# A change to a kernel

A Trainium2 kernel in raw Bass. Each change is traced through the code before it is run; then its result is given, and at the end why.

## The inputs

From the reference program:

~~~python
kernel_name = 'mk_recurrent_d2_jaxref_r8_50f9f7'
~~~

The reference program's inputs, by name, type and shape:

~~~text
L0_attn_x: float32 [8, 256, 256]
L0_attn_W_qkv: float32 [256, 768]
L0_attn_W_o: float32 [256, 256]
L0_ffn_W1: float32 [1024, 256]
L0_ffn_W2: float32 [256, 1024]
L0_ffn_W3: float32 [1024, 256]
L1_attn_wq: float32 [2048, 256]
L1_attn_wk: float32 [2048, 256]
L1_attn_wv: float32 [2048, 256]
L1_attn_wo: float32 [256, 2048]
L1_attn_q_norm_w: float32 [128]
L1_attn_k_norm_w: float32 [128]
L1_attn_rope_cos: float32 [256, 64]
L1_attn_rope_sin: float32 [256, 64]
L1_ffn_gate_w: float32 [16, 256]
L1_ffn_gate_b: float32 [16]
L1_ffn_w1_shared: float32 [256, 176]
L1_ffn_w2_shared: float32 [176, 256]
L1_ffn_w3_shared: float32 [256, 176]
L1_ffn_w1_routed: float32 [16, 256, 176]
L1_ffn_w2_routed: float32 [16, 176, 256]
L1_ffn_w3_routed: float32 [16, 256, 176]
~~~

## The kernel

This version passes the check below. Parts that the changes do not touch are left out, as marked.

~~~python
import concourse.bass as bass
from concourse import mybir
from contextlib import ExitStack
F32 = mybir.dt.float32
F32R = mybir.dt.float32r
BF16 = mybir.dt.bfloat16
ALU = mybir.AluOpType
ACT = mybir.ActivationFunctionType
AX = mybir.AxisListType
P = 128
NB, T, D = 8, 256, 256
# ... lines 12 to 20 stand in the diff
NU = H1 // 2
CAP = 50.0
NE, TOPK, HE = 16, 4, 176
NR = NE * HE // P
NC = NR + 2
# ... lines 26 to 32 stand in the diff
            return ctx.enter_context(nc.semaphore(name))
        def sb(name, shape, dt=F32, stack=ctx):
            return stack.enter_context(nc.sbuf_tensor(name, shape, dt))
        banks = [ctx.enter_context(nc.psum_tensor(f"bank{i}", [P, 512], F32)) for i in range(2)]
        trio = ctx.enter_context(nc.psum_tensor("trio", [P, 3, 512], F32))
        more = ctx.enter_context(nc.psum_tensor("more", [P, 3, 512], F32))
        xs_all = sb("x_all", [P, NT, D])
        probT = sb("probT", [P, NB * T], F32R)
        ident = sb("ident", [P, P])
        raw = sb("raw", [P, 2, 2048])
        qk_scale = sb("qk_scale", [P, H1])
        tri_mul = sb("tri_mul", [P, P])
        half_pow = sb("half_pow", [P, 8])
# ... lines 46 to 52 stand in the diff
        w2_a = sa("w2_a", [P, NJ * D])
# ... lines 54 to 66 stand in the diff
        pT0 = sa("pT0", [P, 3, GH, P])
        rden0 = sa("rden0", [P, NG, TT, GH])
        y0 = sa("y0", [P, TT, D])
        th0, hid = sa("th0", [P, 2, T]), sa("hid", [P, 2, T])
        hid_h, hid_l = sa("hid_h", [P, 4, T], F32R), sa("hid_l", [P, 4, T], F32R)
        wvo_h, wvo_l = sa("wvo_h", [P, 1280], F32R), sa("wvo_l", [P, 1280], F32R)
        gate_bias, before = sa("gate_bias", [P, NE]), sa("before", [P, NE, NE])
        st1, mv1, ve1, rs1 = sa("st1", [P, TT, 6]), sa("mv1", [P, TT, 2]), sa("ve1", [P, TT]), sa("rs1", [P, TT])
        waited = sa("waited", [P, 1])
# ... lines 76 to 113 left out
        x0_loaded, x_loaded, consts_loaded = sem("x0_loaded"), sem("x_loaded"), sem("consts_loaded")
        ident_loaded, w2_loaded = sem("ident_loaded"), sem("w2_loaded")
        raw_loaded = [sem("raw_loaded0"), sem("raw_loaded1")]
        out_stored = sem("out_stored")
        consts_made, rope_made, pow_made = sem("consts_made"), sem("rope_made"), sem("pow_made")
        wa_hi, wa_lo = sem("wa_hi"), sem("wa_lo")
        fw_step, fw_hi, fw_lo, fw_done, w2_hi, w2_lo = (sem(n) for n in (
            "fw_step", "fw_hi", "fw_lo", "fw_done", "w2_hi", "w2_lo"))
        xT0_ps, qk0_ps, v0_ps, s0_ps, pT0_ps, y0_ps, yT0_ps, o0_ps, up_ps, down_ps = (sem(n) for n in (
            "xT0_ps", "qk0_ps", "v0_ps", "s0_ps", "pT0_ps", "y0_ps", "yT0_ps", "o0_ps", "up_ps", "down_ps"))
        xT1_ps, lgT_ps, lg_ps, probT_ps = (sem(n) for n in ("xT1_ps", "lgT_ps", "lg_ps", "probT_ps"))
        xT0h_sb, v0_sb, exp0, pT0_sb, yT0h_sb, s0_sb, th0_sb, hidh_sb = (sem(n) for n in (
# ... lines 126 to 138 stand in the diff
        qk1_ps, v1_ps, qT1_ps, kT1_ps, s1_ps, y1_ps, yT1_ps, o1_ps = (sem(n) for n in (
            "qk1_ps", "v1_ps", "qT1_ps", "kT1_ps", "s1_ps", "y1_ps", "yT1_ps", "o1_ps"))
        xs_sb, sq_sb, v1_sb, qT1_sb, tanh1, exp1, yT1h_sb, bw_hi = (sem(n) for n in (
            "xs_sb", "sq_sb", "v1_sb", "qT1_sb", "tanh1", "exp1", "yT1h_sb", "bw_hi"))
        ssq_sb, msq_sb, rstd_sb, qn_sb, masked1 = (sem(n) for n in ("ssq_sb", "msq_sb", "rstd_sb", "qn_sb", "masked1"))
        kT1_sb, rden1_sb, y1_sb, yT1l_sb, acc1, bw_lo, v1_ones = (sem(n) for n in (
            "kT1_sb", "rden1_sb", "y1_sb", "yT1l_sb", "acc1", "bw_lo", "v1_ones"))
        up1_ps, gate_ps, prob_ps, down1_ps, gT_ps = (sem(n) for n in ("up1_ps", "gate_ps", "prob_ps", "down1_ps", "gT_ps"))
        h3_sb, u_sb, th1_sb, wu_sb, z1_sb, z1h_sb, z1l_sb, acc_sb = (sem(n) for n in (
# ... lines 148 to 154 stand in the diff
            eng.wait_ge(s, value)
# ... lines 156 to 175 stand in the diff
            sp.dma_start(cosT_sb[:], rope_cosT).then_inc(consts_loaded, 16)
            sp.dma_start(sinT_sb[:], rope_sinT).then_inc(consts_loaded, 16)
            sp.dma_start(xs_all[:, TT:NT // 2, :],
                         x[1:NB // 2].rearrange("b (t p) d -> p (b t) d", p=P)).then_inc(x_loaded, 16)
            sp.wait_ge(wa_hi, 1)
            sp.wait_ge(wa_lo, 1)
            sp.dma_start(raw[:, 0, :], pack_w1).then_inc(raw_loaded[0], 16)
            sp.wait_ge(wa_hi, 2)
            sp.wait_ge(wa_lo, 2)
            sp.dma_start(raw[:, 1, :], pack_w3).then_inc(raw_loaded[1], 16)
# ... lines 186 to 188 left out
            sp.wait_ge(wa_hi, 4)
            sp.wait_ge(wa_lo, 4)
            sp.wait_ge(fw_lo, 1)
            for n in range(2):
                sp.dma_start(raw[:, (A_LOADS + n) % 2, :], pack_attn[n]).then_inc(raw_loaded[(A_LOADS + n) % 2], 16)
            def store_norm(b):
                sp.wait_ge(xT1l_sb, b + 1)
                for s, part in enumerate((xT1h_c, xT1l_c)):
                    sp.dma_start(xT1_dram[s, bass.ds(b, 1)].rearrange("a p n -> p (a n)"),
                                 part[:].bitcast(F32).rearrange("p k t -> p (k t)")).then_inc(xT1_stored, 16)
            def load_norm(b):
                sp.wait_ge(xT1_stored, 32 * (b + 1) if b == NB - 1 else 32 * (NB - 1))
# ... lines 201 to 222 left out
            with sp.Fori(0, C_PAIRS // 2 - 1) as w:
                for n in range(2):
# ... lines 225 to 228 left out
                    sp.dma_start(raw[:, half, 0:1792],
                                 pack_moe[bass.ds(2 * w + n + 2, 1)].rearrange("a p n -> p (a n)"))\
                      .then_inc(raw_loaded[half], 16)
# ... lines 232 to 235 left out
            sp.wait_ge(out_stored, 16 * (NT // 2))
        @block.tensor
        def _(pe):
            def bank(n):
                return banks[n % 2]
            def three(o, wh, wl, mh, ml, first, last):
                pe.matmul(o, wh, mh, start=first, stop=False)
                pe.matmul(o, wl, mh, start=False, stop=False)
                return pe.matmul(o, wh, ml, start=False, stop=last)
# ... lines 245 to 251 left out
            def up(b, j):
                n = UP_BANK[j]
                o = banks[n][:, :].rearrange("p (g t) -> p g t", g=2)
                for g, (wh, wl) in enumerate(((w1_h, w1_l), (w3_h, w3_l))):
                    for k in range(KD):
                        last = three(o[:, g, :], wh[:, k, j * P:(j + 1) * P], wl[:, k, j * P:(j + 1) * P],
# ... lines 258 to 276 stand in the diff
                for i in blocks:
                    n = 3 * g + i
                    after(pe, pT0_sb, 12 * b + n - 1)
                    o = more[:, n % 2, :].rearrange("p (h q) -> p h q", h=GH)
                    for h in range(GH):
# ... lines 282 to 295 left out
            def down(b, j):
                pe.wait_ge(hidl_sb, 8 * b + j + 1)
                o = more[:, 2, :].rearrange("p (t d) -> p t d", t=TT)
                for t in range(TT):
                    c = slice(t * P, (t + 1) * P)
                    pe.matmul(o[:, t, :], hid_h[:, j % 4, c], w2_h[:, j, :], start=(j == 0 and t == 0), stop=False,
                              skip_group_check=True)
                    pe.matmul(o[:, t, :], hid_l[:, j % 4, c], w2_h[:, j, :], start=False, stop=False, skip_group_check=True)
                    last = pe.matmul(o[:, t, :], hid_h[:, j % 4, c], w2_l[:, j, :], start=False, stop=j == NJ - 1,
                                     skip_group_check=True)
# ... lines 306 to 313 left out
            def logits_T(b, n=0):
                pe.wait_ge(xT1l_sb, b + 1)
# ... lines 316 to 337 left out
            def project_out(b):
# ... lines 339 to 341 left out
                for tt in range(TT):
                    for k in range(KD):
                        c = slice(tt * P, (tt + 1) * P)
                        pe.matmul(o[:, tt, :], yT0h[:, k, c], wo[0][:, k, :], start=k == 0, stop=False)
# ... lines 346 to 357 stand in the diff
                o = banks[0][:, :].rearrange("p (t d) -> p t d", t=TT)
                wv = [w[:, 0:512].rearrange("p (k d) -> p k d", k=KD) for w in (wvo_h, wvo_l)]
                for tt in range(TT):
                    for k in range(KD):
                        c = slice(tt * P, (tt + 1) * P)
                        pe.matmul(o[:, tt, :], xT0h[:, k, c], wv[0][:, k, :], start=k == 0, stop=False)
                        pe.matmul(o[:, tt, :], xT0l[:, k, c], wv[0][:, k, :], start=False, stop=False)
                        last = pe.matmul(o[:, tt, :], xT0h[:, k, c], wv[1][:, k, :], start=False, stop=k == KD - 1)
                last.then_inc(v0_ps, 1)
            def batch(b, first, final):
                t = b - 1
                pe.wait_ge(xT0l_sb, b + 1)
                if first:
                    pe.wait_ge(wa_lo, 1)
# ... lines 372 to 393 stand in the diff
                pe.wait_ge(hid_sb, 8 * b + 1)
                up(b, 2)
                scores(b, 1)
                probs_T(b, 0, (0, 1))
                pe.wait_ge(hid_sb, 8 * b + 2)
# ... lines 399 to 401 left out
                pe.wait_ge(hid_sb, 8 * b + 3)
                up(b, 3)
                if first:
                    pe.wait_ge(fw_lo, 1)
                    pe.wait_ge(hid_sb, 4)
# ... lines 407 to 419 left out
                pe.wait_ge(hid_sb, 8 * b + 4)
# ... lines 421 to 673 left out
                        last = pe.transpose(o[:, t, k * P:(k + 1) * P], g_o[:, k, c:c + P], ident[:])
                last.then_inc(gT_ps, 1)
# ... lines 676 to 690 stand in the diff
                    for h in range(GH):
                        c = slice(h * P, (h + 1) * P)
                        if t == 0:
                            o, i = pex[:, 0, h, :], trio[:, 0, c]
                        else:
                            o, i = pex[:, 1:3, h, :], trio[:, 1:3, c]
# ... lines 697 to 705 left out
            def gate_tanh(b, j):
# ... lines 707 to 709 left out
                act.activation(th0[:, j % 2, :], banks[n][:, 0:T], ACT.Tanh, scale=0.5).then_inc(th0_sb, 1)
            def hidden_hi(b, j):
                act.wait_ge(hid_sb, 8 * b + j + 1)
                after(act, down_ps, 8 * b + j - 3)
                act.activation(hid_h[:, j % 4, :], hid[:, j % 2, :], ACT.Copy).then_inc(hidh_sb, 1)
# ... lines 715 to 719 left out
            def norm_T1(b, n=0):
# ... lines 721 to 723 left out
                act.activation(xT1h_c[:].rearrange("p k t -> p (k t)"), banks[n][:, :], ACT.Copy).then_inc(xT1h_sb, 1)
            def logits_T(b, n=0):
                act.wait_ge(lgT_ps, b + 1)
                act.activation(lgT[:], banks[n][:, 0:T], ACT.Copy).then_inc(lgT_sb, 1)
            def logits_tanh(b):
                act.wait_ge(lg_ps, b + 1)
                o = banks[1][:, 0:TT * P].rearrange("p (t e) -> p t e", t=TT)
                act.activation(r_th[:], o[:, :, 0:NE], ACT.Tanh, scale=0.5).then_inc(rth_sb, 1)
            def route_T(b, n=0):
                act.wait_ge(probT_ps, b + 1)
                act.activation(probT[:, bass.ds(b * T, T)], banks[n][:, 0:T], ACT.Copy).then_inc(probT_sb, 1)
            def project_out(b):
                act.wait_ge(o0_ps, b + 1)
                after(act, x1_sb, b)
                act.activation(s0[:].rearrange("p t d -> p (t d)"), banks[0][:, :], ACT.Copy).then_inc(s0_sb, 1)
            def ffn_hi(n, w):
                raw_ready(act, n)
                act.activation(w[:].rearrange("p k c -> p (k c)"), raw[:, n % 2, :], ACT.Copy).then_inc(wa_hi, 1)
            def batch(b, first, final):
# ... lines 743 to 756 stand in the diff
                               ACT.Copy).then_inc(v0_sb, 1)
                if first:
                    ffn_hi(3, w3_h)
                gate_tanh(b, 0)
# ... lines 761 to 766 stand in the diff
                if not first:
                    norm_T1(t)
                probs_T(b, 0, (2,))
                exps(b, 1)
                if first:
# ... lines 772 to 777 stand in the diff
                    for i in range(4):
                        act.wait_ge(fw_done, i + 1)
                        act.activation(w2_h[:, 2 * i:2 * i + 2, :].rearrange("p j d -> p (j d)"), banks[i % 2][:, :],
                                       ACT.Copy, scale=0.5 * float(FF) ** -0.5).then_inc(w2_hi, 1)
# ... lines 782 to 803 left out
                    norm_T0(b + 1)
                hidden_hi(b, 7)
# ... lines 806 to 811 stand in the diff
            with act.Fori(1, NB - 1) as b:
# ... lines 813 to 816 left out
            def unit_hi(v, par, q):
                raw_half = (A_LOADS + par) % 2
                if q == 0:
                    act.wait_ge(raw_loaded[raw_half], (v - par) * 8 + 16 * ((A_LOADS + par) // 2 + 1))
                    after(act, o1_ps, NB * (v - 1))
                c = slice(512 * q, 512 * q + 512)
                act.activation(bw_h[:, par, c], raw[:, raw_half, c], ACT.Copy).then_inc(bw_hi, 1)
            def scores_exp(n, i):
# ... lines 825 to 827 left out
                for h in range(2):
                    act.activation(pT1[:, r, h, 0:T], trio[:, 0, h * T:(h + 1) * T], ACT.Tanh,
                                   scale=rstd[:, r, 2 + h:3 + h])
                    last = act.activation(pT1[:, r, h, T:T + P], trio[:, 1, h * P:(h + 1) * P], ACT.Tanh,
                                          scale=rstd[:, r, 6 + h:7 + h])
                last.then_inc(tanh1, 1)
            def step(n, i, first, last_unit, next_unit):
                def live(lag):
                    return not first or i >= lag
                for tt in range(TT):
# ... lines 838 to 840 left out
                    act.activation(xs[:, i % 2, tt, :, :, :].rearrange("p s h e -> p (s h e)"), banks[tt][:, :],
                                   ACT.Copy).then_inc(xs_sb, 1)
# ... lines 843 to 938 left out
        def _(dve):
# ... lines 940 to 945 left out
            def lo(out, full, hi):
                return dve.tensor_tensor(out=out, in0=full, in1=f32(hi), op=ALU.subtract)
# ... lines 948 to 966 left out
            def normalise(b, xn, mv, rs, rs_sem, xn_sem):
                dve.wait_ge(rs_sem, b + 1)
                for t in range(TT):
                    dve.tensor_scalar(out=xn[:, t, :], in0=tile(b, t), scalar1=mv[:, t, 0:1], scalar2=rs[:, t:t + 1],
                                      op0=ALU.subtract, op1=ALU.mult).then_inc(xn_sem, 1)
            stats(0, st0, mv0, ve0, st0_sb, mv0_sb, ve0_sb)
# ... lines 973 to 988 stand in the diff
                                  axis=AX.X, op=ALU.max, negate=True).then_inc(max0, 1)
                dve.tensor_reduce(out=nmax[:, g, 1, :], in_=trio[:, 1:3, :].rearrange("p c (h k) -> p h c k", h=GH),
                                  axis=AX.XY, op=ALU.max, negate=True).then_inc(max0, 1)
            def hidden(b, j):
# ... lines 993 to 995 left out
                dve.scalar_tensor_tensor(out=th0[:, r, :], in0=th0[:, r, :], scalar=1.0, in1=banks[n][:, 0:T],
                                         op0=ALU.add, op1=ALU.mult).then_inc(z0_sb, 1)
                dve.wait_ge(z0_sb, 8 * b + j + 1)
                after(dve, hidl_sb, 8 * b + j - 1)
                dve.tensor_tensor(out=hid[:, r, :], in0=banks[n][:, T:2 * T], in1=th0[:, r, :], op=ALU.mult)\
                   .then_inc(hid_sb, 1)
            def heads_out(b, g):
# ... lines 1003 to 1005 left out
                dve.reciprocal(out=rden0[:, g, :, :], in_=o[:, :, :, E0]).then_inc(rden0_sb, 1)
# ... lines 1007 to 1016 left out
            def gate_s(b):
                dve.wait_ge(gf_sb, b + 1)
                dve.wait_ge(s0_sb, b + 1)
                dve.tensor_tensor(out=gate0[:], in0=gate0[:], in1=s0[:], op=ALU.mult).then_inc(sgf_sb, 1)
            def residual(b):
                dve.wait_ge(sgf_sb, b + 1)
                dve.scalar_tensor_tensor(out=seq(b), in0=gate0[:], scalar=0.5, in1=seq(b), op0=ALU.mult, op1=ALU.add)\
                   .then_inc(x1_sb, 1)
# ... lines 1025 to 1028 left out
            def router(b):
# ... lines 1030 to 1055 left out
                lo(r_split[:, :, NE:2 * NE], r_p[:], r_split[:, :, 0:NE]).then_inc(split_sb, 1)
            def butterfly(k):
# ... lines 1058 to 1064 left out
                dve.tensor_tensor(out=o[:, :, k % 2, :], in0=i[:, :, 0, :], in1=i[:, :, 1, :],
                                  op=(ALU.add, ALU.subtract)[k % 2]).then_inc(fw_step, 1)
            def hadamard_lo():
# ... lines 1068 to 1070 left out
                for i in range(4):
                    dve.wait_ge(w2_hi, i + 1)
                    c = slice(2 * i, 2 * i + 2)
                    dve.scalar_tensor_tensor(out=w2_l[:, c, :].rearrange("p j d -> p (j d)"), in0=banks[i % 2][:, :],
                                             scalar=0.5 * float(FF) ** -0.5,
                                             in1=f32(w2_h[:, c, :]).rearrange("p j d -> p (j d)"),
                                             op0=ALU.mult, op1=ALU.subtract).then_inc(w2_lo, 1)
            def batch(b, first, final):
# ... lines 1079 to 1081 left out
                        butterfly(k)
                def ffn_lo(n, wl, wh):
# ... lines 1084 to 1110 stand in the diff
                hidden(b, 2)
                beside(3, 4)
                maxima(b, 1)
# ... lines 1114 to 1120 stand in the diff
                hidden(b, 4)
                maxima(b, 2)
# ... lines 1123 to 1138 left out
                lo(yT0l[:].rearrange("p k t -> p (k t)"), banks[0][:, :], yT0h[:].rearrange("p k t -> p (k t)"))\
                    .then_inc(yT0l_sb, 1)
            norm_T0(0)
# ... lines 1142 to 1147 stand in the diff
            dve.tensor_copy(hadamard_r[:], hadamard[:])
            dve.tensor_scalar(out=gate_bias[:], in0=gate_bias[:], scalar1=0.5, scalar2=None, op0=ALU.add)\
# ... lines 1150 to 1156 left out
            def unit_lo(v, par, q):
# ... lines 1158 to 1160 left out
                lo(bw_l[:, par, c], raw[:, half, c], bw_h[:, par, c]).then_inc(bw_lo, 1)
            def squares(n, i, tt):
                dve.wait_ge(xs_sb, 2 * n + tt + 1)
                x_qk = xs[:, i % 2, tt, :, :, :].rearrange("p s h e -> p (s h e)")
                dve.tensor_tensor(out=sq[:, tt, :], in0=x_qk, in1=x_qk, op=ALU.mult).then_inc(sq_sb, 1)
                dve.wait_ge(sq_sb, 2 * n + tt + 1)
                dve.tensor_reduce(out=ssq[:, i % 2, tt, :], in_=sq[:, tt, :].rearrange("p (h e) -> p h e", h=4),
                                  axis=AX.X, op=ALU.add).then_inc(ssq_sb, 1)
            def mean_squares(n, i):
                dve.wait_ge(ssq_sb, 2 * n + 2)
                dve.tensor_scalar(out=msq[:, i % 2, :], in0=ssq[:, i % 2, :, :].rearrange("p t h -> p (t h)"),
                                  scalar1=1.0 / E1, scalar2=RMS_EPS, op0=ALU.mult, op1=ALU.add).then_inc(msq_sb, 1)
            def key_T(n, i, unit):
                dve.wait_ge(kT1_ps, n + 1)
                dve.tensor_tensor(out=kT1[:, i % 2, :, :], in0=more[:, 2, :].rearrange("p (h t) -> p h t", h=2),
                                  in1=qk_scale[:, bass.ds(2 * unit, 2)].unsqueeze(2).to_broadcast([P, 2, T]),
                                  op=ALU.mult).then_inc(kT1_sb, 1)
# ... lines 1178 to 1256 left out
            def four_chunks(w, first, final):
                for i in range(16):
# ... lines 1259 to 1281 left out
                    else:
                        dve.wait_ge(wu_sb, m + 1)
                        dve.wait_ge(th1_sb, m + 1)
                        dve.scalar_tensor_tensor(out=z1[:, r, :], in0=th1[:, r, :], scalar=1.0, in1=w_u[:, r, :],
                                                 op0=ALU.add, op1=ALU.mult).then_inc(z1_sb, 1)
# ... lines 1287 to 1295 left out
            for n in range(NBLK):
                dve.wait_ge(tho_sb, n + 1)
                after(dve, gT_ps, 2 * n)
                dve.scalar_tensor_tensor(out=g_o[:], in0=th_o[:], scalar=1.0, in1=acc[:, :, n * BLK:(n + 1) * BLK],
                                         op0=ALU.add, op1=ALU.mult).then_inc(go_sb, 1)
                for b in (2 * n, 2 * n + 1):
                    dve.wait_ge(gT_ps, b + 1)
                    s = s_acc[:, 2 * b:2 * b + 2, :].rearrange("p t d -> p (t d)")
                    dve.tensor_tensor(out=s, in0=banks[b % 2][:, :], in1=s, op=ALU.mult).then_inc(so_sb, 1)
                    dve.wait_ge(so_sb, b + 1)
                    xb = xs_all[:, 2 * b:2 * b + 2, :].rearrange("p t d -> p (t d)")
                    dve.scalar_tensor_tensor(out=xb, in0=s, scalar=0.25, in1=xb, op0=ALU.mult, op1=ALU.add)\
                       .then_inc(o_sb_made, 1)
# ... lines 1309 to 1315 stand in the diff
                pool.wait_ge(ve_sem, b + 1)
                pool.tensor_tensor(out=rs[:], in0=ve[:], in1=half_pow[:, 0:TT], op=ALU.pow).then_inc(rs_sem, 1)
# ... lines 1318 to 1342 stand in the diff
                    hidden_lo(b, j)
                if not final:
                    inverse_root(b + 1, ve0, rs0, ve0_sb, rs0_sb)
                for j in range(5, NJ):
# ... lines 1347 to 1349 left out
            pool.tensor_tensor(out=cosT_sb[:], in0=cosT_sb[:], in1=cosT_sb[:], op=ALU.mult).then_inc(rope_made, 1)
            pool.tensor_tensor(out=sinT_sb[:], in0=sinT_sb[:], in1=sinT_sb[:], op=ALU.mult).then_inc(rope_made, 1)
            pool.wait_ge(rope_made, 2)
            pool.tensor_tensor(out=cosT_sb[:], in0=cosT_sb[:], in1=sinT_sb[:], op=ALU.add).then_inc(rope_made, 1)
            pool.wait_ge(rope_made, 3)
            pool.tensor_tensor(out=cosT_sb[:], in0=cosT_sb[:], in1=col[0], op=ALU.mult).then_inc(rope_made, 1)
            pool.wait_ge(rope_made, 4)
            pool.tensor_tensor(out=cosT_sb[:], in0=cosT_sb[:], in1=col[1], op=ALU.mult).then_inc(rope_made, 1)
            pool.wait_ge(rope_made, 5)
            pool.tensor_scalar(out=qk_scale[:], in0=cosT_sb[:], scalar1=float(E1) ** -0.5 / CAP, scalar2=0.0,
                               op0=ALU.mult, op1=ALU.add).then_inc(rope_made, 1)
# ... lines 1361 to 1376 left out
            def mask(n, i):
                pool.wait_ge(exp1, n + 1)
                p = pT1[:, i % 2, :, :].rearrange("p h (c t) -> p h c t", c=3)[:, :, ::2, :]
                pool.tensor_tensor(out=p, in0=p, in1=tri_mul[:].unsqueeze(1).unsqueeze(1).to_broadcast([P, 2, 2, P]),
                                   op=ALU.mult).then_inc(masked1, 1)
# ... lines 1382 to 1401 left out
def _layouts(x, W_qkv, W_o, W1, W2, W3, wq, wk, wv, wo, gate_w, w1s, w2s, w3s, w1r, w2r, w3r):
    import numpy as np
# ... lines 1404 to 1414 stand in the diff
    attn = []
    for n in range(NU):
        r = slice(2 * E1 * n, 2 * E1 * (n + 1))
        both = np.concatenate([wq[r].T, wk[r].T], 1)
        attn.append(np.concatenate([chunks(both).reshape(P, -1), chunks(np.ascontiguousarray(wv[r].T)).reshape(P, -1),
                                    chunks(np.ascontiguousarray(wo[:, r].T)).reshape(P, -1)], 1))
# ... lines 1421 to 1429 left out
    expert_rows = np.zeros((P, NC * P), f)
    for e in range(NE):
        expert_rows[[e, NE + e], e * HE:(e + 1) * HE] = 1
    moe = []
    for n in range(NC // 2):
# ... lines 1435 to 1441 stand in the diff
                pack_attn=np.stack(attn), pack_moe=np.stack(moe))
def _rotations(rope_cos, rope_sin):
    import numpy as np
    return {n: np.repeat(np.asarray(v)[:H1].T, 2, axis=0) for n, v in (("rope_cosT", rope_cos), ("rope_sinT", rope_sin))}
def _constants():
    import numpy as np
    f = np.float32
    r = np.arange(P)
    hadamard = np.array([[1.0]])
# ... lines 1451 to 1466 stand in the diff
           L1_ffn_gate_w, L1_ffn_gate_b, L1_ffn_w1_shared, L1_ffn_w2_shared, L1_ffn_w3_shared, L1_ffn_w1_routed,
           L1_ffn_w2_routed, L1_ffn_w3_routed):
    import numpy as np
    import concourse.bacc as bacc
    from concourse.bass_utils import run_bass_kernel_spmd
    a = [np.asarray(v) for v in (L0_attn_x, L0_attn_W_qkv, L0_attn_W_o, L0_ffn_W1, L0_ffn_W2, L0_ffn_W3, L1_attn_wq,
# ... lines 1473 to 1484 left out
~~~

## The check

Each version is built for the chip and then run in the instruction-level simulator with its race detector on. The run must end, and the outputs must be finite and agree with the reference within bounds. A version can fail by a data race, a semaphore race, a deadlock, NaN or inf, wrong values, a read of memory that it has not written, or a refusal by the build. The simulator fills memory that was never written with NaN and refuses most reads of bytes that still belong to an earlier tile.

## Change 1, to the kernel above

~~~diff
--- before.py
+++ after.py
@@ -12,9 +12,10 @@
 TT, KD = T // P, D // P
 NT = NB * TT
 H0, E0 = 16, 16
-HP = 32
-NG = H0 * HP // P
-GH = H0 // NG
+GH = 4
+NG = H0 // GH
+GR = GH * E0
+KR = GR + 2
 FF = 1024
 NJ = FF // P
 H1, E1 = 16, 128
@@ -26,7 +27,7 @@
 NBLK, BLK = 4, 512
 LN_EPS, RMS_EPS = 1e-5, 1e-6
 def build(nc, x, pack_qk, pack_vo, pack_w1, pack_w3, pack_w2, pack_attn, pack_moe, gate_b, q_norm, k_norm,
-          rope_cosT, rope_sinT, ident_c, hadamard_c, tri_add_c, tri_mul_c, alibi_q_c, alibi_k_c, before_c, out):
+          rope_cosT, rope_sinT, ident_c, hadamard_c, tri_add_c, tri_mul_c, alibi_q_c, alibi_k_c, head_mask_c, before_c, out):
     ctx = ExitStack()
     with ctx:
         def sem(name):
@@ -46,7 +47,7 @@
         a_stack = ExitStack()
         def sa(name, shape, dt=F32):
             return sb(name, shape, dt, a_stack)
-        wqk_h, wqk_l = sa("wqk_h", [P, 2, KD, 512], F32R), sa("wqk_l", [P, 2, KD, 512], F32R)
+        wqk_h, wqk_l = sa("wqk_h", [P, KD, NG * P], F32R), sa("wqk_l", [P, KD, NG * P], F32R)
         w1_h, w1_l = sa("w1_h", [P, KD, FF], F32R), sa("w1_l", [P, KD, FF], F32R)
         w3_h, w3_l = sa("w3_h", [P, KD, FF], F32R), sa("w3_l", [P, KD, FF], F32R)
         w2_h, w2_l = sa("w2_h", [P, NJ, D], F32R), sa("w2_l", [P, NJ, D], F32R)
@@ -54,13 +55,14 @@
         hadamard, hadamard_r = sa("hadamard", [P, P]), sa("hadamard_r", [P, P], F32R)
         ident_b, tri_add = sa("ident_b", [P, P], BF16), sa("tri_add", [P, GH, P], BF16)
         tri_add32 = sa("tri_add32", [P, P])
-        alibi_q, alibi_k = sa("alibi_q", [P, NG]), sa("alibi_k", [P, T])
+        head_mask = sa("head_mask", [P, GH])
         cosT_sb, sinT_sb, norm_w = sa("cosT_sb", [P, H1]), sa("sinT_sb", [P, H1]), sa("norm_w", [P, 2])
         st0, mv0, ve0, rs0 = sa("st0", [P, TT, 6]), sa("mv0", [P, TT, 2]), sa("ve0", [P, TT]), sa("rs0", [P, TT])
         xn0 = sa("xn0", [P, TT, D])
         xT0h, xT0l = sa("xT0h", [P, KD, T], F32R), sa("xT0l", [P, KD, T], F32R)
-        qT0, kT0 = sa("qT0", [P, 2, T]), sa("kT0", [P, NG, T])
-        qz0 = sa("qz0", [P, NG, GH, T])
+        qT0h, qT0l = sa("qT0h", [P, NG, T], F32R), sa("qT0l", [P, NG, T], F32R)
+        kT0, kz0 = sa("kT0", [P, 2, T]), sa("kz0", [P, GH, T])
+        kz0h, kz0l = sa("kz0h", [P, 2, GH, T], F32R), sa("kz0l", [P, 2, GH, T], F32R)
         v0 = sa("v0", [P, TT, H0, E0 + 1])
         nmax = sa("nmax", [P, NG, 2, GH])
         pex = sa("pex", [P, 3, GH, P])
@@ -126,13 +128,13 @@
             "xT0h_sb", "v0_sb", "exp0", "pT0_sb", "yT0h_sb", "s0_sb", "th0_sb", "hidh_sb"))
         thf_sb, xT1h_sb, lgT_sb, rth_sb, probT_sb = (sem(n) for n in (
             "thf_sb", "xT1h_sb", "lgT_sb", "rth_sb", "probT_sb"))
-        qT0_sb, qz0_sb, qz0_zero, xT1_stored = (sem(n) for n in (
-            "qT0_sb", "qz0_sb", "qz0_zero", "xT1_stored"))
+        kT0_sb, qT0h_sb, qT0l_sb, kz0_sb, kz0h_sb, kz0l_sb, alibi_hi, alibi_lo, xT1_stored = (sem(n) for n in (
+            "kT0_sb", "qT0h_sb", "qT0l_sb", "kz0_sb", "kz0h_sb", "kz0l_sb", "alibi_hi", "alibi_lo", "xT1_stored"))
         xT1_loaded = [sem(f"xT1_loaded{b}") for b in range(NB)]
         st0_sb, mv0_sb, ve0_sb, rs0_sb, xn0_sb = (sem(n) for n in ("st0_sb", "mv0_sb", "ve0_sb", "rs0_sb", "xn0_sb"))
         st1_sb, mv1_sb, ve1_sb, rs1_sb, xn1_sb = (sem(n) for n in ("st1_sb", "mv1_sb", "ve1_sb", "rs1_sb", "xn1_sb"))
-        xT0l_sb, xT1l_sb, qk0_sb, max0, z0_sb, hid_sb, hidl_sb = (sem(n) for n in (
-            "xT0l_sb", "xT1l_sb", "qk0_sb", "max0", "z0_sb", "hid_sb", "hidl_sb"))
+        xT0l_sb, xT1l_sb, max0, z0_sb, hid_sb, hidl_sb = (sem(n) for n in (
+            "xT0l_sb", "xT1l_sb", "max0", "z0_sb", "hid_sb", "hidl_sb"))
         rden0_sb, y0_sb, yT0l_sb, gf_sb, sgf_sb, x1_sb, route, split_sb = (sem(n) for n in (
             "rden0_sb", "y0_sb", "yT0l_sb", "gf_sb", "sgf_sb", "x1_sb", "route", "split_sb"))
         split_hi = sem("split_hi")
@@ -148,7 +150,7 @@
             "h3_sb", "u_sb", "th1_sb", "wu_sb", "z1_sb", "z1h_sb", "z1l_sb", "acc_sb"))
         cw_hi, cw_lo, rows_made, tho_sb, go_sb, so_sb, o_sb_made = (sem(n) for n in (
             "cw_hi", "cw_lo", "rows_made", "tho_sb", "go_sb", "so_sb", "o_sb_made"))
-        N_CONST = 11
+        N_CONST = 12
         def after(eng, s, value):
             if isinstance(value, int) and value <= 0:
                 return
@@ -156,20 +158,23 @@
         A_LOADS, C_PAIRS = 4, NC // 2
         def raw_ready(eng, n):
             eng.wait_ge(raw_loaded[n % 2], 16 * (n // 2 + 1))
-        QK_BANK = (1, 1, 0, 1)
         UP_BANK = (1, 0, 1, 1, 1, 1, 0, 1)
         MIX_BANK = (0, 0, 1, 1)
+        alibi_q = kz0[GR:KR, :, :].rearrange("p h t -> p (h t)")
+        alibi_k = xs_all[GR:KR, NT // 2:NT, :].rearrange("p t d -> p (t d)")
         block = ctx.enter_context(nc.Block())
         @block.sync
         def _(sp):
             sp.dma_start(xs_all[:, 0:TT, :], x[0].rearrange("(t p) d -> p t d", p=P)).then_inc(x0_loaded, 16)
             sp.dma_start(ident[:], ident_c).then_inc(ident_loaded, 16)
-            sp.dma_start(raw[:, 0, :], pack_qk).then_inc(raw_loaded[0], 16)
+            sp.dma_start(raw[:, 0, 0:KD * NG * P], pack_qk).then_inc(raw_loaded[0], 16)
             sp.dma_start(raw[:, 1, 0:1280], pack_vo).then_inc(raw_loaded[1], 16)
             sp.dma_start(w2_a[:], pack_w2).then_inc(w2_loaded, 16)
-            for dst, src in ((alibi_q, alibi_q_c), (alibi_k, alibi_k_c), (tri_add32, tri_add_c),
+            for dst, src in ((head_mask, head_mask_c), (tri_add32, tri_add_c),
                              (hadamard, hadamard_c), (tri_mul, tri_mul_c), (before, before_c)):
                 sp.dma_start(dst[:], src).then_inc(consts_loaded, 16)
+            sp.dma_start(alibi_q, alibi_q_c).then_inc(consts_loaded, 16)
+            sp.dma_start(alibi_k, alibi_k_c).then_inc(consts_loaded, 16)
             sp.dma_start(gate_bias[:], gate_b.partition_broadcast(P)).then_inc(consts_loaded, 16)
             sp.dma_start(norm_w[:, 0:1], q_norm).then_inc(consts_loaded, 16)
             sp.dma_start(norm_w[:, 1:2], k_norm).then_inc(consts_loaded, 16)
@@ -258,19 +263,19 @@
                                      xT0h[:, k, :], xT0l[:, k, :], k == 0, k == KD - 1)
                 last.then_inc(up_ps, 1)
             def scores(b, g):
-                pe.wait_ge(qz0_sb, 4 * b + g + 1)
-                pe.wait_ge(qk0_sb, 4 * b + g + 1)
+                pe.wait_ge(kz0l_sb, 4 * b + g + 1)
+                pe.wait_ge(qT0l_sb, 2 * b + g // 2 + 1)
                 after(pe, exp0, 4 * b + g)
-                for t in range(TT):
-                    pe.matmul(trio[:, 2 * t, :], ident_b[:], tri_add[:].rearrange("p h k -> p (h k)"),
-                              start=True, stop=False, skip_group_check=True)
-                    for h in range(GH):
-                        last = pe.matmul(trio[:, 2 * t, h * P:(h + 1) * P], qz0[:, g, h, t * P:(t + 1) * P],
-                                         kT0[:, g, t * P:(t + 1) * P], start=False, stop=h == GH - 1,
-                                         skip_group_check=True)
-                for h in range(GH):
-                    last = pe.matmul(trio[:, 1, h * P:(h + 1) * P], qz0[:, g, h, P:T], kT0[:, g, 0:P],
-                                     start=True, stop=True)
+                for i, (qt, kt) in enumerate(((0, 0), (1, 0), (1, 1))):
+                    o, c = trio[:, i, :], slice(qt * P, (qt + 1) * P)
+                    q = [v[0:KR, g, c] for v in (qT0h, qT0l)]
+                    k = [v[0:KR, g % 2, :, kt * P:(kt + 1) * P] for v in (kz0h, kz0l)]
+                    if qt == kt:
+                        pe.matmul(o, ident_b[:], tri_add[:].rearrange("p h k -> p (h k)"), start=True, stop=False)
+                    o = o.rearrange("p (h k) -> p h k", h=GH)
+                    pe.matmul(o, q[0], k[0], start=qt != kt, stop=False)
+                    pe.matmul(o, q[0], k[1], start=False, stop=False)
+                    last = pe.matmul(o, q[1], k[0], start=False, stop=True)
                 last.then_inc(s0_ps, 1)
             def probs_T(b, g, blocks):
                 pe.wait_ge(exp0, 4 * b + g + 1)
@@ -346,12 +351,12 @@
                         pe.matmul(o[:, tt, :], yT0l[:, k, c], wo[0][:, k, :], start=False, stop=False)
                         last = pe.matmul(o[:, tt, :], yT0h[:, k, c], wo[1][:, k, :], start=False, stop=k == KD - 1)
                 last.then_inc(o0_ps, 1)
-            def queries_keys(b, g):
-                o = banks[QK_BANK[g]][:, :].rearrange("p (s t) -> p s t", s=2)
-                for s in range(2):
+            def queries_keys(b, pair):
+                o = banks[1][:, :].rearrange("p (g t) -> p g t", g=2)
+                for n in range(2):
+                    c = slice((2 * pair + n) * P, (2 * pair + n + 1) * P)
                     for k in range(KD):
-                        c = slice(g * P, (g + 1) * P)
-                        last = three(o[:, s, :], wqk_h[:, s, k, c], wqk_l[:, s, k, c], xT0h[:, k, :], xT0l[:, k, :],
+                        last = three(o[:, n, :], wqk_h[:, k, c], wqk_l[:, k, c], xT0h[:, k, :], xT0l[:, k, :],
                                      k == 0, k == KD - 1)
                 last.then_inc(qk0_ps, 1)
             def values(b):
@@ -372,22 +377,19 @@
                 queries_keys(b, 0)
                 if not first:
                     project_out(t)
-                pe.wait_ge(qk0_sb, 4 * b + 1)
+                pe.wait_ge(qT0l_sb, 2 * b + 1)
                 queries_keys(b, 1)
                 after(pe, s0_sb, b)
-                queries_keys(b, 2)
-                pe.wait_ge(qk0_sb, 4 * b + 2)
-                queries_keys(b, 3)
-                pe.wait_ge(qk0_sb, 4 * b + 3)
                 if first:
                     pe.wait_ge(wa_lo, 2)
                 values(b)
                 if first:
                     pe.wait_ge(consts_made, 1)
+                    pe.wait_ge(alibi_lo, 2)
                 scores(b, 0)
                 if first:
                     pe.wait_ge(wa_lo, 4)
-                pe.wait_ge(qk0_sb, 4 * b + 4)
+                pe.wait_ge(qT0l_sb, 2 * b + 2)
                 up(b, 0)
                 pe.wait_ge(v0_sb, b + 1)
                 up(b, 1)
@@ -676,15 +678,23 @@
         @block.scalar
         def _(act):
             raw_ready(act, 0)
-            act.activation(wqk_h[:].rearrange("p s k c -> p (s k c)"), raw[:, 0, :], ACT.Copy).then_inc(wa_hi, 1)
+            act.activation(wqk_h[:].rearrange("p k c -> p (k c)"), raw[:, 0, 0:KD * NG * P], ACT.Copy).then_inc(wa_hi, 1)
             def norm_T0(b):
                 act.wait_ge(xT0_ps, b + 1)
                 act.activation(xT0h[:].rearrange("p k t -> p (k t)"), banks[0][:, :], ACT.Copy).then_inc(xT0h_sb, 1)
-            def group_q(b, g):
-                act.wait_ge(qk0_ps, 4 * b + g + 1)
-                after(act, qz0_sb, 4 * b + g - 1)
-                act.activation(qT0[:, g % 2, :], banks[QK_BANK[g]][:, 0:T], ACT.Copy, scale=float(E0) ** -0.5)\
-                   .then_inc(qT0_sb, 1)
+            def queries_keys(b, pair):
+                act.wait_ge(qk0_ps, 2 * b + pair + 1)
+                after(act, kz0_sb, 4 * b + 2 * pair)
+                act.activation(kT0[0:GR, :, :].rearrange("p g t -> p (g t)"), banks[1][GR:2 * GR, :], ACT.Copy)\
+                   .then_inc(kT0_sb, 1)
+                after(act, s0_ps, 4 * (b - 1) + 2 * pair + 2)
+                act.activation(qT0h[0:GR, 2 * pair:2 * pair + 2, :].rearrange("p g t -> p (g t)"),
+                               banks[1][0:GR, :], ACT.Copy).then_inc(qT0h_sb, 1)
+            def head_keys(b, g):
+                act.wait_ge(kz0_sb, 4 * b + g + 1)
+                after(act, s0_ps, 4 * b + g - 1)
+                act.activation(kz0h[0:GR, g % 2, :, :].rearrange("p h t -> p (h t)"),
+                               kz0[0:GR, :, :].rearrange("p h t -> p (h t)"), ACT.Copy).then_inc(kz0h_sb, 1)
             def exps(b, g):
                 act.wait_ge(max0, 8 * b + 2 * g + 2)
                 for t in range(TT):
@@ -743,14 +753,14 @@
                 t = b - 1
                 if not first:
                     gate_out(t)
-                group_q(b, 0)
+                queries_keys(b, 0)
                 if not first:
                     project_out(t)
-                group_q(b, 1)
+                head_keys(b, 0)
+                queries_keys(b, 1)
                 if first:
                     ffn_hi(2, w1_h)
-                group_q(b, 2)
-                group_q(b, 3)
+                head_keys(b, 1)
                 act.wait_ge(v0_ps, b + 1)
                 after(act, y0_ps, 4 * b)
                 act.activation(v0[:, :, :, 0:E0], banks[0][:, :].rearrange("p (t h e) -> p t h e", t=TT, h=H0),
@@ -761,6 +771,7 @@
                 exps(b, 0)
                 gate_tanh(b, 1)
                 hidden_hi(b, 0)
+                head_keys(b, 2)
                 hidden_hi(b, 1)
                 gate_tanh(b, 2)
                 probs_T(b, 0, (0, 1))
@@ -772,6 +783,7 @@
                     act.wait_ge(fw_step, 6)
                     act.activation(w2_h[:].rearrange("p j d -> p (j d)"), raw[:, 1, :], ACT.Copy).then_inc(fw_hi, 1)
                 hidden_hi(b, 2)
+                head_keys(b, 3)
                 gate_tanh(b, 3)
                 hidden_hi(b, 3)
                 if first:
@@ -806,6 +818,11 @@
                 act.wait_ge(yT0_ps, b + 1)
                 act.activation(yT0h[:].rearrange("p k t -> p (k t)"), banks[0][:, :], ACT.Copy).then_inc(yT0h_sb, 1)
             norm_T0(0)
+            act.wait_ge(consts_loaded, 16 * N_CONST)
+            act.activation(qT0h[GR:KR, :, :].rearrange("p g t -> p (g t)"), alibi_q, ACT.Copy)\
+               .then_inc(alibi_hi, 1)
+            act.activation(kz0h[GR:KR, :, :, :].rearrange("p g h t -> p (g h t)"),
+                           alibi_k, ACT.Copy).then_inc(alibi_hi, 1)
             raw_ready(act, 1)
             act.activation(wvo_h[:], raw[:, 1, 0:1280], ACT.Copy).then_inc(wa_hi, 1)
             batch(0, True, False)
@@ -973,16 +990,25 @@
             normalise(0, xn0, mv0, rs0, rs0_sb, xn0_sb)
             raw_ready(dve, 0)
             dve.wait_ge(wa_hi, 1)
-            lo(wqk_l[:].rearrange("p s k c -> p (s k c)"), raw[:, 0, :], wqk_h[:].rearrange("p s k c -> p (s k c)"))\
+            lo(wqk_l[:].rearrange("p k c -> p (k c)"), raw[:, 0, 0:KD * NG * P], wqk_h[:].rearrange("p k c -> p (k c)"))\
                 .then_inc(wa_lo, 1)
             def norm_T0(b):
                 dve.wait_ge(xT0h_sb, b + 1)
                 lo(xT0l[:].rearrange("p k t -> p (k t)"), banks[0][:, :], xT0h[:].rearrange("p k t -> p (k t)"))\
                     .then_inc(xT0l_sb, 1)
-            def group_k(b, g):
-                dve.wait_ge(qT0_sb, 4 * b + g + 1)
-                dve.tensor_tensor(out=kT0[:, g, :], in0=banks[QK_BANK[g]][:, T:2 * T], in1=alibi_k[:], op=ALU.add)\
-                   .then_inc(qk0_sb, 1)
+            def head_keys(b, g):
+                dve.wait_ge(kT0_sb, 2 * b + g // 2 + 1)
+                after(dve, kz0l_sb, 4 * b + g)
+                dve.tensor_tensor(out=kz0[0:GR, :, :], in0=kT0[0:GR, g % 2, :].unsqueeze(1).to_broadcast([GR, GH, T]),
+                                  in1=head_mask[0:GR, :].unsqueeze(2).to_broadcast([GR, GH, T]), op=ALU.mult)\
+                   .then_inc(kz0_sb, 1)
+            def head_keys_lo(b, g):
+                dve.wait_ge(kz0h_sb, 4 * b + g + 1)
+                lo(kz0l[0:GR, g % 2, :, :], kz0[0:GR, :, :], kz0h[0:GR, g % 2, :, :]).then_inc(kz0l_sb, 1)
+            def queries_lo(b, pair):
+                dve.wait_ge(qT0h_sb, 2 * b + pair + 1)
+                lo(qT0l[0:GR, 2 * pair:2 * pair + 2, :].rearrange("p g t -> p (g t)"), banks[1][0:GR, :],
+                   qT0h[0:GR, 2 * pair:2 * pair + 2, :].rearrange("p g t -> p (g t)")).then_inc(qT0l_sb, 1)
             def maxima(b, g):
                 dve.wait_ge(s0_ps, 4 * b + g + 1)
                 dve.tensor_reduce(out=nmax[:, g, 0, :], in_=trio[:, 0, :].rearrange("p (h k) -> p h k", h=GH),
@@ -1084,27 +1110,30 @@
                     dve.wait_ge(wa_hi, n + 1)
                     lo(wl[:].rearrange("p k c -> p (k c)"), raw[:, n % 2, :], wh[:].rearrange("p k c -> p (k c)"))\
                         .then_inc(wa_lo, 1)
-                group_k(b, 0)
                 if not first:
                     gate_out(t)
-                group_k(b, 1)
+                head_keys(b, 0)
+                queries_lo(b, 0)
+                head_keys_lo(b, 0)
                 if first:
                     ffn_lo(2, w1_l, w1_h)
                 else:
                     gate_s(t)
-                group_k(b, 2)
-                if not first:
-                    residual(t)
-                group_k(b, 3)
+                head_keys(b, 1)
+                queries_lo(b, 1)
+                head_keys_lo(b, 1)
                 if first:
                     ffn_lo(3, w3_l, w3_h)
                 else:
+                    residual(t)
                     stats(t, st1, mv1, ve1, st1_sb, mv1_sb, ve1_sb, b)
                 maxima(b, 0)
                 beside(0)
                 hidden(b, 0)
                 beside(1)
+                head_keys(b, 2)
                 hidden(b, 1)
+                head_keys_lo(b, 2)
                 beside(2)
                 if not first:
                     normalise(t, xn1, mv1, rs1, rs1_sb, xn1_sb)
@@ -1114,7 +1143,9 @@
                 if not first:
                     norm_T1(t)
                 beside(5)
+                head_keys(b, 3)
                 hidden(b, 3)
+                head_keys_lo(b, 3)
                 if first:
                     hadamard_lo()
                 heads_out(b, 0)
@@ -1142,6 +1173,12 @@
             raw_ready(dve, 1)
             dve.wait_ge(wa_hi, 2)
             lo(wvo_l[:], raw[:, 1, 0:1280], wvo_h[:]).then_inc(wa_lo, 1)
+            dve.wait_ge(alibi_hi, 2)
+            lo(qT0l[GR:KR, :, :].rearrange("p g t -> p (g t)"), alibi_q,
+               qT0h[GR:KR, :, :].rearrange("p g t -> p (g t)")).then_inc(alibi_lo, 1)
+            lo(kz0l[GR:KR, :, :, :].rearrange("p g h t -> p (g h t)"),
+               alibi_k,
+               kz0h[GR:KR, :, :, :].rearrange("p g h t -> p (g h t)")).then_inc(alibi_lo, 1)
             dve.wait_ge(consts_loaded, 16 * N_CONST)
             dve.tensor_copy(ident_b[:], ident[:])
             dve.tensor_copy(tri_add[:], tri_add32[:].unsqueeze(1).to_broadcast([P, GH, P]))
@@ -1309,7 +1346,6 @@
         @block.gpsimd
         def _(pool):
             pool.memset(half_pow[:], -0.5).then_inc(pow_made, 1)
-            pool.memset(qz0[:].rearrange("p g h t -> p (g h t)"), 0.0).then_inc(qz0_zero, 1)
             pool.memset(v0[:, :, :, E0:E0 + 1], 1.0).then_inc(pow_made, 1)
             pool.memset(r_split[:].bitcast(F32).rearrange("p t e -> p (t e)"), 0.0).then_inc(pow_made, 1)
             def inverse_root(b, ve, rs, ve_sem, rs_sem):
@@ -1318,25 +1354,12 @@
             pool.wait_ge(pow_made, 3)
             inverse_root(0, ve0, rs0, ve0_sb, rs0_sb)
             pool.wait_ge(consts_loaded, 16 * N_CONST)
-            pool.wait_ge(qz0_zero, 1)
-            def one_head_q(b, g):
-                pool.wait_ge(qT0_sb, 4 * b + g + 1)
-                after(pool, s0_ps, 4 * (b - 1) + g + 1)
-                for h in range(GH):
-                    r = slice(HP * h, HP * h + HP)
-                    last = pool.tensor_tensor(out=qz0[r, g, h, :], in0=qT0[r, g % 2, :],
-                                              in1=alibi_q[r, g:g + 1].to_broadcast([HP, T]), op=ALU.add)
-                last.then_inc(qz0_sb, 1)
             def hidden_lo(b, j):
                 pool.wait_ge(hidh_sb, 8 * b + j + 1)
                 pool.tensor_tensor(out=hid_l[:, j % 4, :], in0=hid[:, j % 2, :], in1=hid_h[:, j % 4, :].bitcast(F32),
                                    op=ALU.subtract).then_inc(hidl_sb, 1)
             def batch(b, first, final):
                 t = b - 1
-                after(pool, hidl_sb, NJ * b)
-                for g in range(NG):
-                    one_head_q(b, g)
-                pool.wait_ge(qz0_sb, NG * b + NG)
                 if not first:
                     inverse_root(t, ve1, rs1, ve1_sb, rs1_sb)
                 for j in range(5):
@@ -1404,11 +1427,7 @@
     f = np.float32
     def chunks(w):
         return w.reshape(w.shape[0] // P, P, w.shape[1]).transpose(1, 0, 2)
-    qk = []
-    for s in range(2):
-        w = np.zeros((D, H0, HP), f)
-        w[:, :, :E0] = W_qkv[:, s * D:(s + 1) * D].reshape(D, H0, E0)
-        qk.append(chunks(w.reshape(D, H0 * HP)).reshape(P, -1))
+    qk = chunks(W_qkv[:, :2 * D].reshape(D, 2, NG, GR).transpose(0, 2, 1, 3).reshape(D, 2 * D)).reshape(P, -1)
     gate = np.zeros((D, P), f)
     gate[:, :NE] = gate_w.T
     vo = [chunks(np.ascontiguousarray(w)).reshape(P, -1) for w in (W_qkv[:, 2 * D:], W_o, gate)]
@@ -1435,7 +1454,7 @@
         c = slice(2 * P * n, 2 * P * (n + 1))
         moe.append(np.concatenate([chunks(np.ascontiguousarray(w[:, c])).reshape(P, -1) for w in up] +
                                   [chunks(dn[c]).reshape(P, -1), expert_rows[:, c]], 1))
-    return dict(pack_qk=np.concatenate(qk, 1), pack_vo=np.concatenate(vo, 1),
+    return dict(pack_qk=qk, pack_vo=np.concatenate(vo, 1),
                 pack_w1=chunks(np.ascontiguousarray(W1.T)).reshape(P, -1),
                 pack_w3=chunks(np.ascontiguousarray(W3.T)).reshape(P, -1),
                 pack_w2=chunks(np.ascontiguousarray(W2.T)).reshape(P, -1),
@@ -1451,16 +1470,18 @@
     while hadamard.shape[0] < P:
         hadamard = np.block([[hadamard, hadamard], [hadamard, -hadamard]])
     slopes = f(2.0) ** (f(-8.0) / np.arange(1, H0 + 1, dtype=f))
-    alibi_q, alibi_k = np.zeros((P, NG), f), np.zeros((P, T), f)
+    alibi_q, alibi_k = np.zeros((2, NG, T), f), np.zeros((2, 2, GH, T), f)
     for g in range(NG):
-        for h in range(GH):
-            alibi_q[HP * h + E0, g] = slopes[g * GH + h]
+        alibi_q[g // 2, g] = 1
+        alibi_k[g // 2, g % 2] = slopes[g * GH:(g + 1) * GH, None] * np.arange(T, dtype=f)
+    head_mask = np.zeros((P, GH), f)
     for h in range(GH):
-        alibi_k[HP * h + E0] = np.arange(T)
+        head_mask[h * E0:(h + 1) * E0, h] = f(E0) ** f(-0.5)
     before = np.broadcast_to((np.arange(NE)[None, :] < np.arange(NE)[:, None]), (P, NE, NE))
     return dict(ident_c=np.eye(P, dtype=f), hadamard_c=hadamard.astype(f),
                 tri_add_c=np.where(r[None, :] <= r[:, None], 0.0, -1e30).astype(f),
-                tri_mul_c=(r[:, None] <= r[None, :]).astype(f), alibi_q_c=alibi_q, alibi_k_c=alibi_k,
+                tri_mul_c=(r[:, None] <= r[None, :]).astype(f), alibi_q_c=alibi_q.reshape(2, -1),
+                alibi_k_c=alibi_k.reshape(2, -1), head_mask_c=head_mask,
                 before_c=np.ascontiguousarray(before, f))
 def kernel(L0_attn_x, L0_attn_W_qkv, L0_attn_W_o, L0_ffn_W1, L0_ffn_W2, L0_ffn_W3, L1_attn_wq, L1_attn_wk,
            L1_attn_wv, L1_attn_wo, L1_attn_q_norm_w, L1_attn_k_norm_w, L1_attn_rope_cos, L1_attn_rope_sin,
~~~

### Trace

1. Hunks, in order.
 - Constants: GH=4, NG=4, GR=64, KR=66.
 - `build` gains `head_mask_c`.
 - SBUF: `wqk_h/l` become [P,2,512]. `head_mask`, `qT0h/l`, `kz0` [P,GH,T] and `kz0h/l` [P,2,GH,T] are new; `kT0` becomes [P,2,T]. `qz0` and the alibi tiles go.
 - Semaphores: `kT0_sb`, `qT0h_sb`, `qT0l_sb`, `kz0_sb`, `kz0h_sb`, `kz0l_sb`, `alibi_hi` and `alibi_lo` arrive. `qk0_sb`, `qz0_sb`, `qT0_sb` and `qz0_zero` go. N_CONST=12.
 - `alibi_q` and `alibi_k` become views of `kz0` rows 64:66 and of `xs_all` rows 64:66, tiles 8..15.
 - SP: `pack_qk` is 1024 wide, and the constant loads change.
 - PE: `scores` uses three split products per block; `queries_keys(b, pair)` uses bank 1; waits change in `batch`.
 - ACT: `queries_keys`, `head_keys`, the alibi copies, and the order in `batch`.
 - DVE: `head_keys`, `head_keys_lo`, `queries_lo`, alibi lows, `batch` order.
 - Pool: the zeroing and `one_head_q` go.
 - Host: qk packing, alibi arrays and head mask.

2. Constant count. The loop now has 5 loads, then alibi_q, alibi_k, gate_bias, two norm columns, cos and sin: 5+2+1+2+2 = 12. `N_CONST = 12` agrees.

3. Host packing. `reshape(D, 2, NG, GR).transpose(0, 2, 1, 3)` puts column g*128 + s*64 + r. For group g the matmul output therefore has q on partitions 0..63 and k on 64..127. ACT reads `banks[1][GR:2 * GR, :]` for k and `banks[1][0:GR, :]` for q, which matches. The width is KD*NG*P = 1024 on both sides.

4. Does alibi stay right? For g=3, q row 64+1 holds 1 and row 64 holds 0; k slot 1, row 65, holds slopes[12:16]*position. For g=0, row 64 and slot 0 hold slopes[0:4]. Each group picks its own slopes. The factor E0^-0.5 moved into `head_mask`, which also zeroes the other heads' rows. The values agree with the old formula.

5. `scores` shapes. q is [66,128], k is [66,4,128], and the output is one bank of 512 fp32. Blocks (0,0), (1,0), (1,1) go to trio 0, 1, 2, as `maxima` expects. Diagonal blocks start with the mask matmul, and block 1 starts with q[0]·k[0]. Each has one start over its whole bank, so no other open group loses its bits.

6. Who writes rows 64:66 of the operands? ACT's two copies (`alibi_hi`) and DVE's two subtractions (`alibi_lo`), and PE holds `pe.wait_ge(alibi_lo, 2)` before `scores(0, 0)`. Later writers address only 0:GR. No unwritten row is read.

7. Is the `alibi_k` staging overwritten too early? SP passes `sp.wait_ge(wa_lo, 2)` and then runs lines 186 to 188, which are left out. DVE reads `alibi_k` after its second `wa_lo` increment. If the hidden lines load the upper half of x without a later wait, that would race with the read. The deciding lines are not printed, so nothing is concluded.

8. Bank 1 between pairs. PE waits `qT0l_sb` ≥ 2b+1 before `queries_keys(b, 1)`. That increment is on `queries_lo(b, 0)`, which itself waited on `qT0h_sb`; ACT issued the `kT0` copy earlier on its strict FIFO queue. All readers of pair 0 have finished, so bank 1 is free.

9. Now the cross waits of batch 0. ACT's program is `queries_keys(0,0)`, `head_keys(0,0)`, `queries_keys(0,1)`, `ffn_hi(2, w1_h)`, `head_keys(0,1)`. DVE's is `head_keys(0,0)`, `queries_lo(0,0)`, `head_keys_lo(0,0)`, `ffn_lo(2, w1_l, w1_h)`, `head_keys(0,1)`.
 - ACT `queries_keys(0,0)`: needs `qk0_ps` ≥ 1; `after(kz0_sb, 0)` is skipped. It makes `kT0_sb`=1 and `qT0h_sb`=1.
 - DVE `head_keys(0,0)`: `kT0_sb` ≥ 1 holds, and `kz0_sb` becomes 1.
 - DVE `queries_lo(0,0)`: `qT0l_sb`=1, which lets PE make the second pair, so `qk0_ps`=2.
 - ACT `head_keys(0,0)`: `kz0_sb` ≥ 1 holds; `kz0h_sb`=1.
 - DVE `head_keys_lo(0,0)`: `kz0l_sb`=1.
 - ACT `queries_keys(0,1)`: `qk0_ps` ≥ 2 holds, then `after(act, kz0_sb, 4 * b + 2 * pair)` asks for `kz0_sb` ≥ 2. The value is 1.

10. Who supplies the second `kz0_sb`? Only DVE `head_keys(0,1)`. On DVE it follows `ffn_lo(2, ...)`, which begins with `dve.wait_ge(wa_hi, n + 1)`, that is `wa_hi` ≥ 3. Printed increments of `wa_hi` are wqk (1), wvo (2), `ffn_hi(2, w1_h)` (3) and `ffn_hi(3, w3_h)` (4). The numbering in `ffn_lo` and SP's wait for 4 fit exactly these. The third stands on ACT directly behind `queries_keys(0,1)`.

11. Could a queue run past its wait? The Trainium skill's PSUM page states that the ScalarE and VectorE queues are strict FIFO, so `ffn_hi(2)` cannot pass the blocked ACT instruction, nor `head_keys(0,1)` the blocked DVE one. `after` skips only integer values ≤ 0, and here the value is 2. The cycle is closed: ACT waits for `kz0_sb`=2, DVE waits for `wa_hi`=3, and each increment lies behind the other's wait.

12. Later batches do not have this: with `first` false, DVE runs `gate_s(t)` there, which needs `s0_sb`, given by ACT's `project_out(t)` ahead of `queries_keys(b,1)`. The cycle belongs to batch 0 alone, which always runs.

13. Remaining places. `kz0` reuse is guarded by `after(dve, kz0l_sb, 4 * b + g)`. The `kz0h` slot is guarded by `s0_ps` ≥ 4b+g-1, which means group g-2's scores are done. Pool's dropped wait on `qz0_sb` has no reader left. Two-input DVE operands start in equal quadrants wherever both lie in SBUF.

14. Weighing. The wait cycle of steps 9 to 11 is certain on every schedule and arises in the first batch, before any scores. The staging question of step 7 is only possible and rests on hidden lines. The forecast is a deadlock between ScalarE and VectorE in batch 0.

Verdict before the run: it deadlocks (chance of passing: 3 in 100).

### Result

The version deadlocked.

~~~text
DeadlockException: Deadlock detected!
simulate(): machine quiescent with 30 timeline(s) still parked — deadlock:
  core 0 I-10164: parked on SemWait { wait: SyncWait { sync_type: semaphore, id: 140, ant_name: Some("hidh_sb"), wait_mode: sem_ge_imm, wait_value: Some(1), wait_reg: None }, receive_overhead_ns: 35 }
  core 0 I-286: parked on SemWait { wait: SyncWait { sync_type: semaphore, id: 112, ant_name: Some("wa_lo"), wait_mode: sem_ge_imm, wait_value: Some(4), wait_reg: None }, receive_overhead_ns: 12 }
  core 0 I-5366: parked on SemWait { wait: SyncWait { sync_type: semaphore, id: 149, ant_name: Some("kz0_sb"), wait_mode: sem_ge_imm, wait_value: Some(2), wait_reg: None }, receive_overhead_ns: 8 }
[cut]
~~~

## Trying a fix

Steps 9 to 11 found it: I-5366, parked on `kz0_sb` at 2, is ScalarE's `queries_keys(0, 1)`; `wa_lo` at 4 and `hidh_sb` at 1 follow; the list is cut. VectorE must supply `head_keys(b, 1)` before `ffn_lo`. Step 7's likely staging race gets a wait on `alibi_lo`.

~~~diff
--- before.py
+++ after.py
@@ -189,4 +189,5 @@
             sp.wait_ge(wa_lo, 2)
             sp.dma_start(raw[:, 1, :], pack_w3).then_inc(raw_loaded[1], 16)
+            sp.wait_ge(alibi_lo, 2)
             sp.wait_ge(fw_step, 4)
             sp.dma_start(xs_all[:, NT // 2:NT, :],
@@ -1116,9 +1117,9 @@
                 queries_lo(b, 0)
                 head_keys_lo(b, 0)
+                head_keys(b, 1)
                 if first:
                     ffn_lo(2, w1_l, w1_h)
                 else:
                     gate_s(t)
-                head_keys(b, 1)
                 queries_lo(b, 1)
                 head_keys_lo(b, 1)
~~~

The moved `head_keys(b, 1)` needs only `kT0_sb` at 2b+1 and `kz0l_sb` at 4b+1, both available there, so ScalarE gets `kz0_sb` at 2 and reaches `ffn_hi(2, w1_h)`. The wait on `alibi_lo` depends only on loads issued earlier, so it closes no cycle. The risk is a second fault hidden by the deadlock, in values or in left-out lines; passing is still more likely than not. Chance of passing: 77 in 100.

The patched version passed the check.

The run confirms that batch 0 gets past the cycle, under the simulator's order; the patched version was not run on a chip. The move cures the fault. The wait on `alibi_lo` guessed at left-out lines and was not tested alone. The patch's context shows that the load of the upper half of `xs_all` already waits for `fw_step` at 4. The only printed increment of `fw_step` is in VectorE's `butterfly`, called in its `batch`, behind the `alibi_lo` subtractions. So the printed lines do not support calling the staging race likely, and by them the added wait is redundant. "depends only on loads issued earlier" is false: VectorE raises it after `alibi_hi` ≥ 2, though ahead of its batch 0.

## Why change 1 failed

The deciding rule is in the code's waits, with the strict FIFO queues from the Trainium skill's PSUM page: an increment behind a blocked instruction cannot arrive. Before the change `group_q` waited on `qz0_sb`, raised by GpSimd, and `group_q(b, 1)` skipped that wait in batch 0. A chip would hang too: the skill's page on hangs lists unsatisfiable semaphore waits as a cause. Not run on a chip.

The trace in hindsight. The forecast was right, by the real cause. Steps 9 to 11 decided it.

Step 14's "before any scores" misleads: `scores(0, 0)` needs `kz0l_sb` ≥ 1, `qT0l_sb` ≥ 1, `alibi_lo` ≥ 2 and `consts_made` ≥ 1, none behind the cycle. The parked `wa_lo` ≥ 4 fits TensorE past those scores: SP asks for `wa_hi` ≥ 4 first, and `wa_hi` stays at 2.

Step 7 rested on left-out lines and rightly left the `alibi_k` staging open. The patched version keeps that staging but adds a wait on `alibi_lo`, so its run does not tell whether the staging was at fault without that wait.

To carry over. When a change adds or moves a wait between in-order engines, list what each engine must issue before the awaited increment, including one-time `if first:` work, and look for a chain of waits, direct or through other engines, that leads back to the blocked engine.
